# Two-layer graph network with routed experts and 30 recurrent steps

A Trainium2 kernel in raw Bass, and a series of changes to it. Each change is traced through the code, then its result is given.

The kernel runs as a series of blocks: the graph layers, an expert block over 33 tiles of 256 token slots, a standardising block and 30 recurrent steps. In each block every engine has its own program, and only semaphore counts order one engine against another. The expert block works two steps per loop trip with buffers picked by the parity `b`; weights and gathered tokens are split into a rounded high part by the Scalar engine and a remainder by the Vector engine, the hidden activations into both parts by the Vector engine, and the Tensor engine sums three products of the parts. The recurrent steps treat 26 row tiles as 13 groups of two. They pass through fixed slot lags on the four compute engines, with the count in each slot's wait computed from the slot number and the loop trip.

## The inputs

The reference program's inputs, by name, type and shape:

~~~text
x: float32 [3327, 256]
adj: float32 [3327, 3327]
L0_gnn_W: float32 [256, 256]
L0_ffn_Wg: float32 [8, 256]
L0_ffn_bg: float32 [8]
L0_ffn_W1: float32 [8, 1024, 256]
L0_ffn_b1: float32 [8, 1024]
L0_ffn_W2: float32 [8, 256, 1024]
L0_ffn_b2: float32 [8, 256]
L1_gnn_W: float32 [256, 256]
L1_gnn_b: float32 [256]
L1_ffn_ln_w: float32 [256]
L1_ffn_ln_b: float32 [256]
L1_ffn_W: float32 [256, 256]
L1_ffn_b: float32 [256]
~~~

## The kernel

This version passes the check below. Parts that the changes do not touch are left out, as marked.

~~~python
from contextlib import ExitStack
import concourse.bass as bass
from concourse import mybir
F32 = mybir.dt.float32
F32R = mybir.dt.float32r
U32 = mybir.dt.uint32
I32 = mybir.dt.int32
ALU = mybir.AluOpType
ACT = mybir.ActivationFunctionType
AX = mybir.AxisListType
P = 128
N = 3327
NT = (N + P - 1) // P
NPAD = NT * P
LAST = N - (NT - 1) * P
D = 256
KD = D // P
E = 8
H = 1024
HB = H // P
LN_EPS = 1e-5
STEPS = 30
PT = 3
PANEL = PT * P
PANELS = NT // PT
LT = NT - PANELS * PT
LPANEL = LT * P
CT = 2
CHUNKS = NT // CT
CW = CT * PANEL
LCW = CT * LPANEL
TW = 256
REG = ((N + TW - 1) // TW + 1) * TW
TILES = (2 * N + E * (TW - 1)) // TW
SLOTS = E * REG + (TILES + 1) * TW
ROWS = NPAD + TW
KMAX = (N + TW - 1) // TW
INITP = SLOTS // (2 * TW)
# ... lines 39 to 74 left out
def wait_apart(eng, sem, value, passed):
    eng.wait_ge(sem, value)
    eng.sem_inc(passed, 1)
def tensors(nc, stack):
    def sb(name, shape, dt=F32):
        return stack.enter_context(nc.sbuf_tensor(name, shape, dt))
    def ps(name, shape, dt=F32):
        return stack.enter_context(nc.psum_tensor(name, shape, dt))
    return sb, ps
def semaphores(nc, stack, tag):
# ... lines 85 to 89 left out
    def sem(name):
        held.append(nc.alloc_semaphore(f"{tag}_{name}"))
        return held[-1]
# ... lines 93 to 99 left out
        def _(pool):
            pool.memset(g.ident[:], 0.0)
            pool.memset(g.ones[:], 1.0)
            pool.memset(g.negones[:], -1.0)
            pool.memset(g.mhalf[:], -0.5).then_inc(filled, 1)
            pool.wait_ge(filled, 1)
            pool.affine_select(out=g.ident[:], in_=g.ident[:], compare_op=ALU.not_equal, fill=1.0, base=0,
                               pattern=[[-1, P]], channel_multiplier=1)
            pool.affine_select(out=g.before[:], in_=g.ones[:], compare_op=ALU.is_gt, fill=0.0, base=0,
                               pattern=[[1, P]], channel_multiplier=-1)
            pool.affine_select(out=g.valid[:], in_=g.ones[:], compare_op=ALU.is_ge, fill=0.0, base=LAST - 1,
                               pattern=[[0, P]], channel_multiplier=-1).then_inc(filled, 1)
            pool.wait_ge(filled, 2)
def support_block(nc, g, x_in, w0, adjt, adjl, sp_, route):
    with ExitStack() as ctx:
# ... lines 115 to 148 left out
        GROUPS = [(0, 4), (4, 8), (8, CHUNKS)]
        WHOLE = PANELS * PT
# ... lines 151 to 153 left out
        def _(sp):
            sp.dma_start(g.x[:], x_in.rearrange("(t p) d -> p t d", p=P)).then_inc(x_loaded, 16)
            sp.dma_start(w[:], w0.rearrange("(k p) n -> p k n", p=P)).then_inc(w_loaded, 16)
            with sp.Fori(0, PANELS) as p:
                for c in range(CHUNKS):
                    if c in (a for a, _ in GROUPS):
                        sp.wait_ge(chunks_used, p * 3 + group_of[c] + 1)
                    sp.dma_start(ring[:, c, :], adjt[bass.ds((p * CHUNKS + c) * P, P), :]).then_inc(chunk_loaded[c], 16)
            for c in range(CHUNKS):
                if c in (a for a, _ in GROUPS):
                    sp.wait_ge(chunks_used, PANELS * 3 + group_of[c] + 1)
                sp.dma_start(ring[:, c, 0:LCW], adjl[c * P:(c + 1) * P, :]).then_inc(chunk_loaded[c], 16)
            sp.wait_ge(filled, 2)
            sp.dma_start(route.xn_rows[NPAD:ROWS, :].rearrange("(t p) d -> p t d", p=P), zero[:]).then_inc(stored, 16)
            sp.dma_start(route.table.rearrange("(p m) c -> p m c", p=INITP),
                         init[:].rearrange("p a m c -> p (a m) c")).then_inc(stored, 16)
            sp.dma_start(route.wg_sb[:], route.wg.rearrange("(k p) e -> p k e", p=P)).then_inc(stored, 16)
            sp.dma_start(route.bg_sb[:], route.bg.broadcast_to([P, E])).then_inc(stored, 16)
            sp.wait_ge(stored, 64)
# ... lines 173 to 225 left out
        def _(pool):
            chain = Chain(pool, pchain)
            pool.iota(route.rev_i[:], [[-1, E]], base=E, channel_multiplier=0)
            pool.iota(route.reg_i[:], [[REG, E]], base=0, channel_multiplier=0)
            pool.iota(route.k_i[:], [[TW, KMAX]], base=0, channel_multiplier=0)
            pool.iota(route.t_i[:], [[1, TILES + 1]], base=0, channel_multiplier=0).then_inc(filled, 1)
            pool.iota(route.token[:], [[P, NT]], base=0, channel_multiplier=1)
            pool.iota(init[:, :, :, 0], [[0, 2], [1, TW]], base=NPAD, channel_multiplier=0)
            pool.memset(init[:, :, :, 1], 0)
            pool.memset(zero[:], 0.0).then_inc(filled, 1)
            pool.wait_ge(stats_done, 1)
            chain(pool.tensor_tensor(rstd[:], veps[:], g.mhalf[:, 0:NT], ALU.pow))
            chain(pool.tensor_tensor(shift[:], mv[:, :, 0], rstd[:], ALU.mult))
            pool.tensor_scalar(negshift[:], shift[:], -1.0, 0.0, ALU.mult, ALU.add).then_inc(norm_done, 1)
            for k, tiles in enumerate((slice(0, WHOLE), slice(WHOLE, NT))):
                pool.wait_ge(deg_done, k + 1)
                pool.tensor_tensor(g.dinv0[:, tiles], deg[:, tiles], g.mhalf[:, tiles], ALU.pow).then_inc(dinv_done, 1)
                pool.tensor_tensor(root[:, tiles], degc[:, tiles], g.mhalf[:, tiles], ALU.pow).then_inc(dinv_done, 1)
        @block.scalar
        def _(act):
            act.wait_ge(norm_done, 1)
            for t in range(NT + 1):
                if t < NT:
                    if t >= 2:
                        act.wait_ge(tr_done, t - 1)
                    act.activation(xn[:, t % 2, :], g.x[:, t, :], ACT.Identity, bias=negshift[:, t:t + 1],
                                   scale=rstd[:, t:t + 1]).then_inc(xn_done, 1)
                    act.wait_ge(tr_done, t + 1)
                    if t >= 2:
                        act.wait_ge(mm_done, t - 1)
                    act.activation(xnT[:, t % 2], psT[t % 2][:], ACT.Copy).then_inc(xnT_done, 1)
                if t >= 1:
                    act.wait_ge(mm_done, t)
                    act.activation(sp_[:, t - 1, :], psS[(t - 1) % 2][:], ACT.Copy).then_inc(sup_done, 1)
        @block.tensor
        def _(pe):
            pe.wait_ge(w_loaded, 16)
            for t in range(NT):
                pe.wait_ge(xn_done, t + 1)
                if t >= 2:
                    pe.wait_ge(xnT_done, t - 1)
                for k in range(KD):
                    last = pe.transpose(psT[t % 2][:, k, :], xn[:, t % 2, k * P:(k + 1) * P], g.ident[:])
                last.then_inc(tr_done, 1)
                pe.wait_ge(xnT_done, t + 1)
                if t >= 2:
                    pe.wait_ge(sup_done, t - 1)
                for k in range(KD):
                    last = pe.matmul(psS[t % 2][:], xnT[:, t % 2, k, :], w[:, k, :], start=(k == 0), stop=(k == KD - 1))
                last.then_inc(mm_done, 1)
            for t in range(NT):
                if t % PT == 0:
                    pe.wait_ge(colsum_done, t // PT + 2)
                last = pe.matmul(psD[:, t:t + 1], colsum[:, t * P:(t + 1) * P], g.ones[:, 0:1], start=True, stop=True)
                if t in (WHOLE - 1, NT - 1):
                    last.then_inc(deg_mm, 1)
def graph_block(nc, g, tag, adjt, adjl, s_row, dinv, column_scale, relu, hn, route=None):
    with ExitStack() as ctx:
        sb, ps = tensors(nc, ctx)
        sem = semaphores(nc, ctx, tag)
        SPLITS = 4
# ... lines 287 to 333 left out
        LINKS = 12 + 3 + 1 + PT + 1 + 4
# ... lines 335 to 385 left out
        def _(act):
# ... lines 387 to 424 left out
            def copy_turned(p, m):
                n = routed(m)
                act.wait_ge(hback, p)
                act.wait_ge(gate_done, p - 1)
                act.activation(hT[:, 0:n, :], psT[:, 0:n, D:2 * D], ACT.Copy).then_inc(hT_done, 1)
            def exponent(p, m):
                n = routed(m)
                act.wait_ge(exp_in, p - 1)
                act.activation(ex[:, 0:n], diff[:, 0:n], ACT.Exp).then_inc(exp_out, 1)
            def panel(p, m):
                if m == 0:
                    round_s(0)
                for c in range(CHUNKS):
                    w = width(m)
                    act.wait_ge(chunk_loaded[c], p * 16 + 16)
                    for q in range(CT):
# ... lines 441 to 443 left out
                        act.activation(hi[:, split_slot(m, j), 0:w], raw[:, c, q * w:(q + 1) * w],
                                       ACT.Copy).then_inc(hi_done, 1)
                    if m == 0 and c + 1 < CHUNKS:
                        round_s(c + 1)
# ... lines 448 to 469 left out
        def _(dve):
# ... lines 471 to 478 left out
            def rest_of_s(c):
                tiles = slice(c * CT, (c + 1) * CT)
                dve.wait_ge(sh_done, c + 1)
                dve.tensor_tensor(sl[:, tiles, :], s_row[:, tiles, :], sh[:, tiles, :].bitcast(F32),
                                  ALU.subtract).then_inc(sl_done, 1)
            def add_s(p, m):
                n, tiles = rows(p, m)
                if m >= 2:
                    dve.wait_ge(act_done, p - 1)
                dve.tensor_copy(dscale[:, 0:n], dinv[:, tiles]).then_inc(dscale_done, 1)
                dve.wait_ge(tr_done, p)
                if m == 1:
                    dve.wait_ge(s_done, CHUNKS)
                dve.tensor_tensor(plus_s[:, 0:n, :], psT[:, 0:n, 0:D], s_row[:, tiles, :], ALU.add).then_inc(add_done, 1)
            def add_to_x(p, m):
                n, tiles = rows(p, m)
                dve.wait_ge(act_done, p)
                dve.tensor_tensor(g.x[:, tiles, :], g.x[:, tiles, :], delta[:, 0:n, :], ALU.add).then_inc(x_done, 1)
            def statistics(p, m):
                n, tiles = rows(p, m)
# ... lines 499 to 506 left out
            def aggregate(p, m):
                n, _ = rows(p, m)
                if m >= 2:
                    dve.wait_ge(shift_done, p - 1)
                wait_apart(dve, st_done, p, passed)
                for t in range(n):
# ... lines 513 to 542 left out
            def choose(p, m):
                n = routed(m)
                dve.tensor_tensor(diff[:, 0:n], best[1][:, 0:n], best[0][:, 0:n], ALU.subtract).then_inc(exp_in, 1)
                last = dve.tensor_tensor(chosen[:, 0:n, :], hot[0][:, 0:n, :], hot[1][:, 0:n, :], ALU.add)
                if m == PANELS + 2:
# ... lines 548 to 619 left out
            def panel(p, m):
# ... lines 621 to 624 left out
                for c in range(CHUNKS):
                    w = width(m)
                    for q in range(CT):
# ... lines 628 to 630 left out
                        dve.tensor_tensor(lo[:, b, 0:w], raw[:, c, q * w:(q + 1) * w], hi[:, b, 0:w].bitcast(F32),
                                          ALU.subtract).then_inc(lo_done, 1)
                    if m == 0 and c + 2 < CHUNKS:
                        scale_s(c + 2)
# ... lines 635 to 666 left out
        def _(pool):
            def scale_and_shift(p, m):
                n, _ = rows(p, m)
                wait_apart(pool, aggr_done, p, passed)
                pool.tensor_scalar(veps[:, 0:n], mv[:, 0:n, 1], 1.0, LN_EPS, ALU.mult, ALU.add).then_inc(eps_done, 1)
                if m >= 2:
                    pool.wait_ge(hn_done, p - 1)
                pool.wait_ge(eps_done, p)
                pool.tensor_tensor(rstd[:, 0:n], veps[:, 0:n], g.mhalf[:, 0:n], ALU.pow).then_inc(rstd_done, 1)
                pool.wait_ge(rstd_done, p)
                pool.tensor_tensor(mr[:, 0:n], mv[:, 0:n, 0], rstd[:, 0:n], ALU.mult).then_inc(mr_done, 1)
                wait_apart(pool, mr_done, p, passed)
                pool.tensor_scalar(shift[:, 0:n], mr[:, 0:n], -1.0, 0.0, ALU.mult, ALU.add).then_inc(shift_done, 1)
            def scatter(p, m):
                n = routed(m)
# ... lines 682 to 700 left out
        def _(pe):
# ... lines 702 to 729 left out
            def rank(p, m):
# ... lines 731 to 733 left out
                pe.matmul(psR[:, 1, 0:n * E], g.before[:], flat, start=True, stop=True)
                pe.matmul(psR[:, 2, 0:n * E], g.ones[:], flat, start=True, stop=True).then_inc(rank_done, 1)
            def finish(p, m):
                if m == PANELS + 1:
# ... lines 738 to 770 left out
def experts_block(nc, g, wall, b1, b2, xn_rows, x_rows, table, sched):
    with ExitStack() as ctx:
        sb, ps = tensors(nc, ctx)
        sem = semaphores(nc, ctx, "moe")
        HALF = TW // P
        W1 = KD * H
        CHW = 512
        NCH = W1 // CHW
        w1raw = sb("moe_w1raw", [P, 2, W1])
        w2raw = sb("moe_w2raw", [P, 2, W1])
        wh = sb("moe_wh", [P, 2, W1], F32R)
        wl = sb("moe_wl", [P, 2, W1], F32R)
        vh = sb("moe_vh", [P, 2, W1], F32R)
        vl = sb("moe_vl", [P, 2, W1], F32R)
        b1s = sb("moe_b1", [P, 2, HB])
        b2s = sb("moe_b2", [P, 2, D])
        meta = sb("moe_meta", [P, 2, HALF, 2], U32)
        meta2 = sb("moe_meta2", [P, 2, HALF, 2], U32)
        xg = sb("moe_xg", [P, 2, HALF, D])
        xh = sb("moe_xh", [P, KD, TW], F32R)
        xl = sb("moe_xl", [P, KD, TW], F32R)
        hr = sb("moe_hr", [P, HB, TW])
        hh = sb("moe_hh", [P, HB, TW], F32R)
        hl = sb("moe_hl", [P, HB, TW], F32R)
        zero = sb("moe_zero", [(ROWS - NPAD) // 4, D])
        yb = sb("moe_yb", [P, 2, HALF, D])
        y = sb("moe_y", [P, 2, HALF, D])
        psX = ps("moe_psX", [P, KD, TW])
        psH = [ps(f"moe_psH{k}", [P, 2, TW]) for k in range(HB // 2)]
        psY = [ps(f"moe_psY{k}", [P, HALF, D]) for k in range(2)]
        w1_loaded = [sem(f"w1_loaded{b}") for b in range(2)]
        w2_loaded = [sem(f"w2_loaded{b}") for b in range(2)]
        small_loaded = [sem(f"small_loaded{k}") for k in range(2)]
        meta_loaded = [sem(f"meta_loaded{k}") for k in range(2)]
        gathered = [sem(f"gathered{k}") for k in range(2)]
        wh_done = sem("wh_done")
        wl_done = sem("wl_done")
        vh_done = sem("vh_done")
        vl_done = sem("vl_done")
        hh_done = sem("hh_done")
        hl_done = sem("hl_done")
        turned = sem("turned")
        xh_done, xl_done = sem("xh_done"), sem("xl_done")
        l1_done = sem("l1_done")
        relu_done = sem("relu_done")
        l2_done = sem("l2_done")
        yb_done = sem("yb_done")
        y_done = sem("y_done")
        copied = sem("copied")
        added = [sem(f"added{k}") for k in range(2)]
        zeroed = sem("zeroed")
        issued = sem("issued")
        passed = sem("passed")
        pairs = HB // 2
        block = ctx.enter_context(nc.Block())
        def expert(sp, t):
            return sp.value_load(sched[0:1, 1, bass.ds(t, 1)] if not isinstance(t, int) else sched[0:1, 1, t:t + 1],
                                 min_val=0, max_val=E - 1)
        def load_first(sp, t, b):
            e = expert(sp, t)
            sp.dma_start(w1raw[:, b, :], wall[bass.ds(e * P, P), 0:W1]).then_inc(w1_loaded[b], 16)
        def load_second(sp, t, b):
            e = expert(sp, t)
            sp.dma_start(w2raw[:, b, :], wall[bass.ds(e * P, P), W1:2 * W1]).then_inc(w2_loaded[b], 16)
        def load_small(sp, t, b):
            e = expert(sp, t)
# ... lines 837 to 844 left out
        def _(sp):
# ... lines 846 to 853 left out
            def ahead(t, b, weights=True, small=True, metas=True):
# ... lines 855 to 859 left out
                if weights:
                    wait_apart(sp, wl_done, t * NCH + 2 * NCH, passed)
                    load_first(sp, t + 3, o)
                if small:
                    sp.wait_ge(relu_done, t * HB + 2 * HB)
                    wait_apart(sp, yb_done, t + 3, passed)
                    load_small(sp, t + 2, b)
                if weights:
                    wait_apart(sp, vl_done, t * NCH + 2 * NCH, passed)
                    load_second(sp, t + 3, o)
            ahead(-1, 1, small=False)
            with sp.Fori(0, (TILES - 3) // 2) as i:
                for b in range(2):
                    ahead(i * 2 + b, b)
            t = TILES - 3
            ahead(t, t % 2, weights=False)
        @block.gpsimd
        def _(pool):
# ... lines 878 to 891 left out
            pool.sem_inc(issued, 1)
            def step(t, i, b, ahead=True):
                o = 1 - b
                if ahead:
                    pool.wait_ge(turned, t + 1)
                    gather(t + 2, b, i + 1)
                    pool.wait_ge(gathered[o], i * 32 + (32 if b == 0 else 64))
                    pool.sem_inc(issued, 1)
                wait_apart(pool, yb_done, t + 3, passed)
                wait_apart(pool, added[b], i * 32 + 32, passed)
                for h in range(HALF):
                    last = pool.tensor_scalar(y[:, b, h, :], yb[:, b, h, :], meta2[:, b, h, 1:2].bitcast(F32), 0.0,
                                              ALU.mult, ALU.add)
                last.then_inc(y_done, 1)
                pool.wait_ge(y_done, t + 3)
                wait_apart(pool, added[o], i * 32 + (32 if b == 0 else 64), passed)
                for h in range(HALF):
                    pool.indirect_dma_start(x_rows, bass.IndirectOffsetOnAxis(ap=meta2[:, b, h, 0:1], axis=0),
                                            y[:, b, h, :], None, compute_op=ALU.add).then_inc(added[b], 16)
# ... lines 911 to 914 left out
            pool.wait_ge(added[0], 32 * (TILES // 2 + 1) + 32)
            pool.wait_ge(added[1], 32 * (TILES // 2) + 32)
            pool.wait_ge(gathered[1], 32 * (TILES // 2 + 1))
        def split_high(act, c, b):
            cols = slice(c * CHW, (c + 1) * CHW)
            act.activation(wh[:, b, cols], w1raw[:, b, cols], ACT.Copy).then_inc(wh_done, 1)
        def split_high2(act, c, b):
            cols = slice(c * CHW, (c + 1) * CHW)
            act.activation(vh[:, b, cols], w2raw[:, b, cols], ACT.Copy).then_inc(vh_done, 1)
        @block.scalar
        def _(act):
            act.wait_ge(w1_loaded[0], 16)
            for c in range(NCH):
                split_high(act, c, 0)
            act.wait_ge(turned, 1)
            act.activation(xh[:], psX[:], ACT.Copy).then_inc(xh_done, 1)
            act.wait_ge(w2_loaded[0], 16)
            for c in range(NCH):
                split_high2(act, c, 0)
            def step(t, i, b, ahead=True):
                o = 1 - b
                for hb in range(HB):
                    if hb == 0:
                        act.wait_ge(small_loaded[b], i * 32 + 32)
                    act.wait_ge(l1_done, t * HB + hb // 2 * 2 + 2)
                    act.wait_ge(hl_done, t * pairs + hb // 2 + 1)
                    act.activation(hr[:, hb, :], psH[hb // 2][:, hb % 2, :], ACT.Relu,
                                   bias=b1s[:, b, hb:hb + 1]).then_inc(relu_done, 1)
                    if ahead and hb % 2 == 1:
                        if hb == 1:
                            act.wait_ge(w1_loaded[o], i * 16 + (16 if b == 0 else 32))
                        split_high(act, hb // 2, o)
                if ahead:
                    act.wait_ge(turned, t + 2)
                    act.activation(xh[:], psX[:], ACT.Copy).then_inc(xh_done, 1)
                    act.wait_ge(w2_loaded[o], i * 16 + (16 if b == 0 else 32))
                    act.wait_ge(l2_done, t + 1)
                    for c in range(NCH):
                        split_high2(act, c, o)
            with act.Fori(0, TILES // 2) as i:
                for b in range(2):
                    step(i * 2 + b, i, b)
            step(TILES - 1, TILES // 2, 0, ahead=False)
        @block.vector
        def _(dve):
            dve.sem_inc(yb_done, 2)
            dve.sem_inc(relu_done, HB)
            dve.sem_inc(y_done, 2)
            dve.sem_inc(hl_done, pairs)
            def split_low2(c, b):
                cols = slice(c * CHW, (c + 1) * CHW)
                dve.tensor_tensor(vl[:, b, cols], w2raw[:, b, cols], vh[:, b, cols].bitcast(F32),
                                  ALU.subtract).then_inc(vl_done, 1)
            def split_low(c, b):
                cols = slice(c * CHW, (c + 1) * CHW)
                dve.tensor_tensor(wl[:, b, cols], w1raw[:, b, cols], wh[:, b, cols].bitcast(F32),
                                  ALU.subtract).then_inc(wl_done, 1)
            for c in range(NCH):
                dve.wait_ge(wh_done, c + 1)
                split_low(c, 0)
            dve.wait_ge(xh_done, 1)
            dve.tensor_tensor(xl[:], psX[:], xh[:].bitcast(F32), ALU.subtract).then_inc(xl_done, 1)
            dve.wait_ge(meta_loaded[0], 16)
            dve.tensor_copy(meta2[:, 0], meta[:, 0]).then_inc(copied, 1)
            def step(t, i, b, ahead=True):
                o = 1 - b
                for k in range(pairs):
                    dve.wait_ge(vh_done, t * NCH + k + 1)
                    split_low2(k, b)
                    blocks = slice(2 * k, 2 * k + 2)
                    dve.wait_ge(relu_done, t * HB + 2 * k + 2 + HB)
                    if k == 0:
                        dve.wait_ge(l2_done, t + 1)
                    dve.tensor_copy(hh[:, blocks, :], hr[:, blocks, :]).then_inc(hh_done, 1)
                    dve.wait_ge(hh_done, t * pairs + k + 1)
                    dve.tensor_tensor(hl[:, blocks, :], hr[:, blocks, :], hh[:, blocks, :].bitcast(F32),
                                      ALU.subtract).then_inc(hl_done, 1)
                if ahead:
                    for k in range(NCH):
                        dve.wait_ge(wh_done, t * NCH + NCH + k + 1)
                        split_low(k, o)
                    dve.wait_ge(xh_done, t + 2)
                    dve.tensor_tensor(xl[:], psX[:], xh[:].bitcast(F32), ALU.subtract).then_inc(xl_done, 1)
                    dve.wait_ge(meta_loaded[o], i * 16 + (16 if b == 0 else 32))
                    dve.wait_ge(added[o], i * 32 + (32 if b == 0 else 64))
                    dve.tensor_copy(meta2[:, o], meta[:, o]).then_inc(copied, 1)
                dve.wait_ge(l2_done, t + 2)
                dve.wait_ge(small_loaded[b], i * 32 + 32)
                dve.wait_ge(y_done, t + 1)
                dve.tensor_tensor(yb[:, b], psY[b][:], b2s[:, b, :].unsqueeze(1).broadcast_to([P, HALF, D]),
                                  ALU.add).then_inc(yb_done, 1)
# ... lines 1006 to 1010 left out
        def _(pe):
            pe.sem_inc(l2_done, 1)
            def turn(b):
                for h in range(HALF):
                    for k in range(KD):
                        last = pe.transpose(psX[:, k, h * P:(h + 1) * P], xg[:, b, h, k * P:(k + 1) * P], g.ident[:])
                last.then_inc(turned, 1)
            pe.wait_ge(gathered[0], 32)
            turn(0)
            def step(t, i, b, ahead=True):
                o = 1 - b
                pe.wait_ge(xl_done, t + 1)
                pe.wait_ge(wl_done, t * NCH + NCH)
                for hb in range(HB):
                    if hb % 2 == 0:
                        pe.wait_ge(relu_done, t * HB + hb + 2)
                    n = 0
                    for k in range(KD):
                        cols = slice(k * H + hb * P, k * H + (hb + 1) * P)
                        for w, x in ((wh, xh), (wh, xl), (wl, xh)):
                            last = pe.matmul(psH[hb // 2][:, hb % 2, :], w[:, b, cols], x[:, k, :],
                                             start=(n == 0), stop=(n == 3 * KD - 1))
                            n += 1
                    last.then_inc(l1_done, 1)
                if ahead:
                    pe.wait_ge(gathered[o], i * 32 + (32 if b == 0 else 64))
                    turn(o)
                pe.wait_ge(yb_done, t + 1)
                for hb in range(HB):
                    if hb % 2 == 0:
                        pe.wait_ge(vl_done, t * NCH + hb // 2 + 1)
                        pe.wait_ge(hl_done, t * pairs + hb // 2 + 1 + pairs)
                    for h in range(HALF):
                        rows = slice(h * P, (h + 1) * P)
                        w2 = slice(hb * D, (hb + 1) * D)
                        for m, (hx, w) in enumerate(((hh, vh), (hh, vl), (hl, vh))):
                            last = pe.matmul(psY[b][:, h, :], hx[:, hb, rows], w[:, b, w2],
                                             start=(hb == 0 and h == 0 and m == 0), stop=(hb == HB - 1 and m == 2),
                                             skip_group_check=True)
                last.then_inc(l2_done, 1)
            with pe.Fori(0, TILES // 2) as i:
                for b in range(2):
                    step(i * 2 + b, i, b)
            step(TILES - 1, TILES // 2, 0, ahead=False)
def standardise_block(nc, g, x_rows, w1, b1, z, scale):
    with ExitStack() as ctx:
        sb, ps = tensors(nc, ctx)
        sem = semaphores(nc, ctx, "std")
        Q = 2
        G = NT // Q
        LOADS = ((0, 6), (6, 14), (14, 20), (20, NT))
        B = 3
# ... lines 1063 to 1101 left out
        def _(sp):
            rows = x_rows[0:NPAD, :].rearrange("(t p) d -> p t d", p=P)
            for k, (first, end) in enumerate(LOADS):
                sp.dma_start(g.x[:, first:end, :], rows[:, first:end, :]).then_inc(x_loaded[k], 16)
                if k == 0:
                    sp.dma_start(w[:], w1.rearrange("(k p) n -> p k n", p=P)).then_inc(w_loaded, 16)
                    sp.dma_start(b[:], b1.broadcast_to([P, D])).then_inc(w_loaded, 16)
        @block.vector
        def _(dve):
            def statistics(k):
# ... lines 1112 to 1120 left out
                dve.wait_ge(aggr_done, k + 1)
                dve.tensor_scalar(veps[:, first:end], mv[:, first:end, 1], LN_EPS, None, ALU.add).then_inc(eps_done, 1)
            statistics(0)
            statistics(1)
# ... lines 1125 to 1135 left out
            for k in range(G):
                dve.tensor_tensor(z[:, group(k), :], z[:, group(k), :], mean[:].unsqueeze(1).broadcast_to([P, Q, D]),
                                  ALU.subtract).then_inc(zc_done, 1)
            dve.wait_ge(var_mm, G)
            dve.tensor_copy(squares[:], psM[0:1, :]).then_inc(squares_done, 1)
# ... lines 1141 to 1152 left out
        def _(pool):
            def scale_and_shift(k):
                first, end = LOADS[k]
                part = slice(first, end)
                pool.wait_ge(eps_done, k + 1)
                pool.tensor_tensor(rstd[:, part], veps[:, part], g.mhalf[:, part], ALU.pow).then_inc(rstd_done, 1)
                pool.wait_ge(rstd_done, k + 1)
                pool.tensor_tensor(shift[:, part], mv[:, part, 0], rstd[:, part], ALU.mult).then_inc(shift_done, 1)
                pool.wait_ge(shift_done, k + 1)
                pool.tensor_scalar(negshift[:, part], shift[:, part], -1.0, 0.0, ALU.mult, ALU.add).then_inc(norm_done, 1)
            for k in range(len(LOADS)):
                scale_and_shift(k)
            for k in range(1, G - 1):
                pool.wait_ge(z_done, k + 1)
                if k >= 2:
                    pool.wait_ge(total_done, k - 1)
                pool.tensor_tensor(total[:], z[:, group(0), :] if k == 1 else total[:], z[:, group(k), :],
                                   ALU.add).then_inc(total_done, 1)
            pool.wait_ge(var_done, 1)
            pool.tensor_tensor(std[:], var[:], half[:], ALU.pow).then_inc(root_done, 1)
        @block.scalar
        def _(act):
            for k in range(G + 1):
                if k < G:
                    if k == 0 or load_of(k) != load_of(k - 1):
                        act.wait_ge(norm_done, load_of(k) + 1)
                    if k >= B:
                        act.wait_ge(tr_done, k - B + 1)
                    for q in range(Q):
                        t = k * Q + q
                        last = act.activation(xn[:, k % B, q, :], g.x[:, t, :], ACT.Identity, bias=negshift[:, t:t + 1],
                                              scale=rstd[:, t:t + 1])
                    last.then_inc(xn_done, 1)
                if k >= 1:
                    act.wait_ge(tr_done, k)
                    if k > B:
                        act.wait_ge(mm_done, k - B)
                    act.activation(xnT[:, (k - 1) % B], psT[(k - 1) % B][:], ACT.Copy).then_inc(xnT_done, 1)
            for k in range(G):
                act.wait_ge(zc_done, k + 1)
                if k >= B:
                    act.wait_ge(var_mm, k - B + 1)
                act.activation(sq[:, k % B], z[:, group(k), :], ACT.Square).then_inc(sq_done, 1)
        @block.tensor
        def _(pe):
            pe.wait_ge(w_loaded, 32)
            AHEAD = 2
# ... lines 1200 to 1241 left out
def steps_block(nc, g, wt_in, lw_in, lb_in, b_in, h0, out):
    with ExitStack() as ctx:
        sb, ps = tensors(nc, ctx)
        sem = semaphores(nc, ctx, "ffn")
        Q = 2
        G = NT // Q
        W = Q * D
        BODY = 4
        R = 4
        FOUR_PASS = (1, 4, 7, 10)
        BY_ACT = (1, 2, 4, 5, 7, 8, 10, 11)
        wt = sb("ffn_wt", [P, KD, D])
        lw = sb("ffn_lw", [P, KD])
        lb = sb("ffn_lb", [P, KD])
        bias = sb("ffn_bias", [1, D])
        wlw = sb("ffn_wlw", [P, KD, D])
# ... lines 1258 to 1261 left out
        vT = sb("ffn_vT", [P, R, Q * KD, P])
        vTh = sb("ffn_vTh", [P, R, Q * KD, P], F32R)
        vTl = sb("ffn_vTl", [P, R, Q * KD, P], F32R)
        th = sb("ffn_th", [P, R, W])
        u = sb("ffn_u", [P, R, W])
        stats = sb("ffn_stats", [P, NT, 6])
        mv = sb("ffn_mv", [P, NT, 2])
        veps = sb("ffn_veps", [P, NT])
        rstd = sb("ffn_rstd", [P, NT])
        mr = sb("ffn_mr", [P, NT])
        shift = sb("ffn_shift", [P, NT])
        vn = sb("ffn_vn", [P, NT, D])
        warm = sb("ffn_warm", [P, 1])
        psT = [ps(f"ffn_psT{k}", [P, Q * KD, P]) for k in range(R)]
        psH = [ps(f"ffn_psH{k}", [P, W]) for k in range(R)]
        psW = psT[0][:, 0:Q, :]
        loaded, wprep, delta_done, w_ready = sem("loaded"), sem("wprep"), sem("delta"), sem("w_ready")
# ... lines 1279 to 1286 left out
        ALL = STEPS * G
        END = (STEPS + 1) * G
        LOW, MM, TANH, U, SILU, STATS, SHIFT, NORM = 1, 3, 4, 4, 5, 6, 7, 9
        block = ctx.enter_context(nc.Block())
        def run(eng, slot):
# ... lines 1292 to 1294 left out
                for k in range(BODY * G):
                    slot(i * (BODY * G) + (2 * G + k), 2 * G + k, i)
            for n in range(STEPS * G, END + NORM):
                slot(n, n, 0)
        def tiles(m):
            return slice(m % G * Q, m % G * Q + Q)
        def chained(m, lag):
            return 0 <= m - lag < ALL
        def split(m):
            return m % G not in FOUR_PASS
        def lows(rounds, m):
            return rounds * (BODY * (G - len(FOUR_PASS))) + len([k for k in range(G, m + 1) if split(k)])
        def by_act(rounds, m):
            return rounds * (BODY * len(BY_ACT)) + len([k for k in range(m + 1) if k % G in BY_ACT])
        @block.sync
        def _(sp):
            sp.dma_start(wt[:], wt_in.rearrange("(k p) n -> p k n", p=P)).then_inc(loaded, 16)
            sp.dma_start(lw[:], lw_in).then_inc(loaded, 16)
            sp.dma_start(lb[:], lb_in).then_inc(loaded, 16)
            sp.dma_start(bias[:], b_in).then_inc(loaded, 16)
            for k in range(G):
                sp.wait_ge(summed, k + 1)
                rows = out[k * Q * P:(k + 1) * Q * P, :] if k < G - 1 else out[k * Q * P:k * Q * P + P, :]
                n = Q if k < G - 1 else 1
                sp.dma_start(rows.rearrange("(q p) d -> p q d", p=P), vn[:, k * Q:k * Q + n, :]).then_inc(stored, 16)
            sp.dma_start(out[(NT - 1) * P:N, :], vn[0:LAST, NT - 1, :]).then_inc(stored, 16)
            sp.wait_ge(stored, (G + 1) * 16)
        @block.tensor
        def _(pe):
# ... lines 1324 to 1327 left out
            for k in range(KD):
                pe.matmul(delta, g.negones[:], wlw[:, k, :], start=False, stop=False)
            pe.matmul(delta, g.ones[0:1, :], bias[0:1, :], start=False, stop=True).then_inc(delta_done, 1)
            pe.wait_ge(w_ready, 3 * KD)
            def slot(n, m, rounds):
                if m < G:
                    if m >= R:
# ... lines 1335 to 1340 left out
                if m < END:
                    gr = m % G
                    pe.wait_ge(vn_done, n - G + 1)
                    if gr in BY_ACT:
                        pe.wait_ge(vn2_done, by_act(rounds, m - G))
                    if m - R >= G:
                        pe.wait_ge(copied, n - R - G + 1)
                        if split(m - R):
                            pe.wait_ge(lo_done, lows(rounds, m - R))
                    for q in range(Q):
                        for k in range(KD):
# ... lines 1352 to 1354 left out
                if G <= m - MM < END:
# ... lines 1356 to 1360 left out
                    if split(w):
                        pe.wait_ge(lo_done, lows(rounds, w))
                        pairs = ((vTh, w2h), (vTh, w2l), (vTl, w2h))
                    else:
# ... lines 1365 to 1374 left out
        def _(act):
            act.wait_ge(w_ready, KD)
            for k in range(KD):
                act.activation(w2h[:, k, :], w2[:, k, :], ACT.Copy).then_inc(w_ready, 1)
            act.activation(warm[:], w2[:, 0, 0:1], ACT.Silu)
            def slot(n, m, rounds):
                if G <= m < END:
                    act.wait_ge(turned, n - G + 1)
                    if m - R >= 0:
                        act.wait_ge(mm_done, n - R + 1)
                    to = vTh if split(m) else vT
                    act.activation(to[:, m % R], psT[m % R][:], ACT.Copy).then_inc(copied, 1)
                if chained(m, TANH):
                    a = (m - TANH) % R
                    act.wait_ge(mm_done, n - TANH + 1)
                    if m - TANH >= R:
                        act.wait_ge(u_done, n - TANH - R + 1)
                    act.activation(th[:, a], psH[a][:], ACT.Tanh).then_inc(th_done, 1)
                if chained(m, SILU):
                    act.wait_ge(u_done, n - SILU + 1)
                    act.activation(vn[:, tiles(m - SILU)].rearrange("p q d -> p (q d)"), u[:, (m - SILU) % R],
                                   ACT.Silu).then_inc(v_done, 1)
                if chained(m, NORM) and (m - NORM) % G in BY_ACT:
                    t = (m - NORM) % G * Q + 1
                    act.wait_ge(shift_done, n - NORM + 1)
                    act.activation(vn[:, t, :], vn[:, t, :], ACT.Identity, scale=rstd[:, t:t + 1],
                                   bias=shift[:, t:t + 1]).then_inc(vn2_done, 1)
            run(act, slot)
        @block.vector
        def _(dve):
            dve.wait_ge(loaded, 64)
            for k in range(KD):
                dve.tensor_scalar(wlw[:, k, :], wt[:, k, :], lw[:, k:k + 1], None, ALU.mult).then_inc(wlw_done, 1)
# ... lines 1408 to 1415 left out
            for k in range(KD):
                dve.tensor_tensor(w2l[:, k, :], w2[:, k, :], w2h[:, k, :].bitcast(F32), ALU.subtract).then_inc(w_ready, 1)
            def slot(n, m, rounds):
                if chained(m, STATS):
                    dve.wait_ge(v_done, n - STATS + 1)
                    for q in range(Q):
                        t = (m - STATS) % G * Q + q
                        last = dve.bn_stats(stats[:, t, :], vn[:, t, :])
                    last.then_inc(st_done, 1)
                if G <= m - LOW < END and split(m - LOW):
                    w = m - LOW
                    dve.wait_ge(copied, n - LOW - G + 1)
                    dve.tensor_tensor(vTl[:, w % R], psT[w % R][:], vTh[:, w % R].bitcast(F32),
                                      ALU.subtract).then_inc(lo_done, 1)
                if chained(m, U):
                    a = (m - U) % R
# ... lines 1432 to 1434 left out
                    dve.scalar_tensor_tensor(out=u[:, a], in0=th[:, a], scalar=0.01, in1=psH[a][:],
                                             op0=ALU.mult, op1=ALU.add).then_inc(u_done, 1)
                if chained(m, STATS):
                    wait_apart(dve, st_done, n - STATS + 1, passed)
                    for q in range(Q):
                        t = (m - STATS) % G * Q + q
                        last = dve.bn_aggr(mv[:, t, :], stats[:, t, :])
                    last.then_inc(aggr_done, 1)
                if ALL <= m - U < END:
                    dve.wait_ge(mm_done, n - U + 1)
                    dve.tensor_tensor(vn[:, tiles(m - U), :], g.x[:, tiles(m - U), :],
                                      psH[(m - U) % R][:].rearrange("p (q d) -> p q d", q=Q),
                                      ALU.add).then_inc(summed, 1)
            run(dve, slot)
        @block.gpsimd
        def _(pool):
            def slot(n, m, rounds):
                if chained(m, STATS):
                    q = tiles(m - STATS)
                    wait_apart(pool, aggr_done, n - STATS + 1, passed)
                    pool.tensor_scalar(veps[:, q], mv[:, q, 1], 1.0, LN_EPS, ALU.mult, ALU.add).then_inc(eps_done, 1)
                if chained(m, SHIFT):
                    q = tiles(m - SHIFT)
                    pool.wait_ge(rstd_done, n - SHIFT + 1)
                    pool.tensor_tensor(mr[:, q], mv[:, q, 0], rstd[:, q], ALU.mult).then_inc(mr_done, 1)
                if chained(m, NORM):
                    wait_apart(pool, shift_done, n - NORM + 1, passed)
                    for q in range(1 if (m - NORM) % G in BY_ACT else Q):
                        t = (m - NORM) % G * Q + q
                        last = pool.tensor_scalar(vn[:, t, :], vn[:, t, :], rstd[:, t:t + 1], shift[:, t:t + 1],
                                                  ALU.mult, ALU.add)
                    last.then_inc(vn_done, 1)
                if chained(m, STATS):
                    q = tiles(m - STATS)
                    pool.wait_ge(eps_done, n - STATS + 1)
                    pool.tensor_tensor(rstd[:, q], veps[:, q], g.mhalf[:, 0:Q], ALU.pow).then_inc(rstd_done, 1)
                if chained(m, SHIFT):
                    q = tiles(m - SHIFT)
                    wait_apart(pool, mr_done, n - SHIFT + 1, passed)
                    pool.tensor_scalar(shift[:, q], mr[:, q], -1.0, 1.0, ALU.mult, ALU.add).then_inc(shift_done, 1)
            run(pool, slot)
def two_layer_graph_network(nc, x, adjt, adjl, w0, wg, bg, wall, eb1, eb2, w1, b1, ffw, lw, lb, fb, out):
    xn_rows = nc.dram_tensor("xn_rows", (ROWS, D), F32, kind="Internal").ap()
    x_rows = nc.dram_tensor("x_rows", (ROWS, D), F32, kind="Internal").ap()
    table = nc.dram_tensor("slot_table", (SLOTS, 2), U32, kind="Internal").ap()
# ... lines 1480 to 1499 left out
def kernel(x, adj, L0_gnn_W, L0_ffn_Wg, L0_ffn_bg, L0_ffn_W1, L0_ffn_b1, L0_ffn_W2, L0_ffn_b2, L1_gnn_W, L1_gnn_b,
# ... lines 1501 to 1524 left out
    aps = {k: nc.dram_tensor(f"in_{k}", a.shape, mybir.dt.from_np(a.dtype), kind="ExternalInput").ap()
           for k, a in arrays.items()}
    out = nc.dram_tensor("out", (N, D), F32, kind="ExternalOutput").ap()
# ... lines 1528 to 1531 left out
~~~

## The check

Each version is built for the chip and then run in the instruction-level simulator with its race detector on. The run must end, and the outputs must be finite and agree with the reference within bounds. A version can fail by a data race (a PSUM bank conflict among them), a semaphore race, a deadlock, NaN or inf, wrong values, a read of memory that it has not written, or a refusal by the build. The simulator fills memory that was never written with NaN and refuses most reads of bytes that still belong to an earlier tile.

## Change 1, to the kernel above

~~~diff
--- before.py
+++ after.py
@@ -822,6 +822,7 @@
         issued = sem("issued")
         passed = sem("passed")
         pairs = HB // 2
+        ORDER = (0, 2, 1, 3)
         block = ctx.enter_context(nc.Block())
         def expert(sp, t):
             return sp.value_load(sched[0:1, 1, bass.ds(t, 1)] if not isinstance(t, int) else sched[0:1, 1, t:t + 1],
@@ -924,7 +925,7 @@
         @block.scalar
         def _(act):
             act.wait_ge(w1_loaded[0], 16)
-            for c in range(NCH):
+            for c in ORDER:
                 split_high(act, c, 0)
             act.wait_ge(turned, 1)
             act.activation(xh[:], psX[:], ACT.Copy).then_inc(xh_done, 1)
@@ -943,7 +944,7 @@
                     if ahead and hb % 2 == 1:
                         if hb == 1:
                             act.wait_ge(w1_loaded[o], i * 16 + (16 if b == 0 else 32))
-                        split_high(act, hb // 2, o)
+                        split_high(act, ORDER[hb // 2], o)
                 if ahead:
                     act.wait_ge(turned, t + 2)
                     act.activation(xh[:], psX[:], ACT.Copy).then_inc(xh_done, 1)
@@ -969,8 +970,8 @@
                 cols = slice(c * CHW, (c + 1) * CHW)
                 dve.tensor_tensor(wl[:, b, cols], w1raw[:, b, cols], wh[:, b, cols].bitcast(F32),
                                   ALU.subtract).then_inc(wl_done, 1)
-            for c in range(NCH):
-                dve.wait_ge(wh_done, c + 1)
+            for k, c in enumerate(ORDER):
+                dve.wait_ge(wh_done, k + 1)
                 split_low(c, 0)
             dve.wait_ge(xh_done, 1)
             dve.tensor_tensor(xl[:], psX[:], xh[:].bitcast(F32), ALU.subtract).then_inc(xl_done, 1)
@@ -990,11 +991,11 @@
                     dve.tensor_tensor(hl[:, blocks, :], hr[:, blocks, :], hh[:, blocks, :].bitcast(F32),
                                       ALU.subtract).then_inc(hl_done, 1)
                 if ahead:
-                    for k in range(NCH):
-                        dve.wait_ge(wh_done, t * NCH + NCH + k + 1)
-                        split_low(k, o)
                     dve.wait_ge(xh_done, t + 2)
                     dve.tensor_tensor(xl[:], psX[:], xh[:].bitcast(F32), ALU.subtract).then_inc(xl_done, 1)
+                    for k, c in enumerate(ORDER):
+                        dve.wait_ge(wh_done, t * NCH + NCH + k + 1)
+                        split_low(c, o)
                     dve.wait_ge(meta_loaded[o], i * 16 + (16 if b == 0 else 32))
                     dve.wait_ge(added[o], i * 32 + (32 if b == 0 else 64))
                     dve.tensor_copy(meta2[:, o], meta[:, o]).then_inc(copied, 1)
@@ -1020,8 +1021,9 @@
             def step(t, i, b, ahead=True):
                 o = 1 - b
                 pe.wait_ge(xl_done, t + 1)
-                pe.wait_ge(wl_done, t * NCH + NCH)
                 for hb in range(HB):
+                    if hb % (HB // 2) == 0:
+                        pe.wait_ge(wl_done, t * NCH + (2 if hb == 0 else NCH))
                     if hb % 2 == 0:
                         pe.wait_ge(relu_done, t * HB + hb + 2)
                     n = 0
@@ -1248,7 +1250,7 @@
         W = Q * D
         BODY = 4
         R = 4
-        FOUR_PASS = (1, 4, 7, 10)
+        FOUR_PASS = (3, 9)
         BY_ACT = (1, 2, 4, 5, 7, 8, 10, 11)
         wt = sb("ffn_wt", [P, KD, D])
         lw = sb("ffn_lw", [P, KD])
@@ -1265,11 +1267,11 @@
         th = sb("ffn_th", [P, R, W])
         u = sb("ffn_u", [P, R, W])
         stats = sb("ffn_stats", [P, NT, 6])
-        mv = sb("ffn_mv", [P, NT, 2])
-        veps = sb("ffn_veps", [P, NT])
-        rstd = sb("ffn_rstd", [P, NT])
-        mr = sb("ffn_mr", [P, NT])
-        shift = sb("ffn_shift", [P, NT])
+        mv = sb("ffn_mv", [P, 2 * NT, 2])
+        veps = sb("ffn_veps", [P, 2 * NT])
+        rstd = sb("ffn_rstd", [P, 2 * NT])
+        mr = sb("ffn_mr", [P, 2 * NT])
+        shift = sb("ffn_shift", [P, 2 * NT])
         vn = sb("ffn_vn", [P, NT, D])
         warm = sb("ffn_warm", [P, 1])
         psT = [ps(f"ffn_psT{k}", [P, Q * KD, P]) for k in range(R)]
@@ -1298,6 +1300,14 @@
                 slot(n, n, 0)
         def tiles(m):
             return slice(m % G * Q, m % G * Q + Q)
+        def column(m):
+            return m % (2 * G) * Q
+        def pair(m):
+            return slice(column(m - 1), column(m - 1) + 2 * Q)
+        def pairs(rounds, m):
+            return rounds * (BODY * G // 2) + m // 2 + 1
+        def closes(m, lag):
+            return chained(m, lag) and (m - lag) % 2 == 1
         def chained(m, lag):
             return 0 <= m - lag < ALL
         def split(m):
~~~

The change splits the experts' first-layer weight chunks in `ORDER`, starts layer one on a partial `wl_done` count, moves the `xl` split earlier, alters `FOUR_PASS` and widens the step statistics buffers. Two things are to be checked: whether the first two chunks of `ORDER` hold every `wh` and `wl` column that blocks 0 to 3 read, and whether `lows` still counts `lo_done` exactly.

`W1` is 2048 and `CHW` 512, so `wh` and `wl` have four chunks per parity. Block `hb` reads columns `k * H + hb * P` onward for `k` 0 and 1, so blocks 0 to 3 read 0–511 and 1024–1535: chunks 0 and 2, the first two of `ORDER`. Scalar issues its splits in `ORDER`, and Vector waits for the matching `wh_done` before splitting the same chunk. So `wl_done` at `t * NCH + 2` covers those chunks, high and low; block 4 waits for all four.

The moved `xl` split waits for `xh_done` at `t + 2`. That copy needs `turned` at `t + 2`, posted behind step `t`'s first layer, and the Trainium skill's TensorE page has matmuls complete in program order. The old `xl` has been read, and nothing there needs step `t + 1`'s `wl_done`.

`split` is now false at residues 3 and 9, so Vector adds 11 to `lo_done` per 13 groups. A trip of 52 groups adds 44, and `lows` multiplies `rounds` by `4 * (13 - 2)`, also 44, then counts split groups from 13 to `m`. The counts match exactly.

Verdict: it passes the check.

Result: the version passed the check.

## Change 2, on top of change 1

~~~diff
--- before.py
+++ after.py
@@ -1406,9 +1406,10 @@
                                    ACT.Silu).then_inc(v_done, 1)
                 if chained(m, NORM) and (m - NORM) % G in BY_ACT:
                     t = (m - NORM) % G * Q + 1
-                    act.wait_ge(shift_done, n - NORM + 1)
-                    act.activation(vn[:, t, :], vn[:, t, :], ACT.Identity, scale=rstd[:, t:t + 1],
-                                   bias=shift[:, t:t + 1]).then_inc(vn2_done, 1)
+                    s = column(m - NORM) + 1
+                    act.wait_ge(shift_done, pairs(rounds, m - NORM))
+                    act.activation(vn[:, t, :], vn[:, t, :], ACT.Identity, scale=rstd[:, s:s + 1],
+                                   bias=shift[:, s:s + 1]).then_inc(vn2_done, 1)
             run(act, slot)
         @block.vector
         def _(dve):
@@ -1448,7 +1449,7 @@
                     wait_apart(dve, st_done, n - STATS + 1, passed)
                     for q in range(Q):
                         t = (m - STATS) % G * Q + q
-                        last = dve.bn_aggr(mv[:, t, :], stats[:, t, :])
+                        last = dve.bn_aggr(mv[:, column(m - STATS) + q, :], stats[:, t, :])
                     last.then_inc(aggr_done, 1)
                 if ALL <= m - U < END:
                     dve.wait_ge(mm_done, n - U + 1)
@@ -1459,28 +1460,29 @@
         @block.gpsimd
         def _(pool):
             def slot(n, m, rounds):
-                if chained(m, STATS):
-                    q = tiles(m - STATS)
+                if closes(m, STATS):
+                    q = pair(m - STATS)
                     wait_apart(pool, aggr_done, n - STATS + 1, passed)
                     pool.tensor_scalar(veps[:, q], mv[:, q, 1], 1.0, LN_EPS, ALU.mult, ALU.add).then_inc(eps_done, 1)
-                if chained(m, SHIFT):
-                    q = tiles(m - SHIFT)
-                    pool.wait_ge(rstd_done, n - SHIFT + 1)
+                if closes(m, SHIFT):
+                    q = pair(m - SHIFT)
+                    pool.wait_ge(rstd_done, pairs(rounds, m - SHIFT))
                     pool.tensor_tensor(mr[:, q], mv[:, q, 0], rstd[:, q], ALU.mult).then_inc(mr_done, 1)
                 if chained(m, NORM):
-                    wait_apart(pool, shift_done, n - NORM + 1, passed)
+                    wait_apart(pool, shift_done, pairs(rounds, m - NORM), passed)
                     for q in range(1 if (m - NORM) % G in BY_ACT else Q):
                         t = (m - NORM) % G * Q + q
-                        last = pool.tensor_scalar(vn[:, t, :], vn[:, t, :], rstd[:, t:t + 1], shift[:, t:t + 1],
+                        s = column(m - NORM) + q
+                        last = pool.tensor_scalar(vn[:, t, :], vn[:, t, :], rstd[:, s:s + 1], shift[:, s:s + 1],
                                                   ALU.mult, ALU.add)
                     last.then_inc(vn_done, 1)
-                if chained(m, STATS):
-                    q = tiles(m - STATS)
-                    pool.wait_ge(eps_done, n - STATS + 1)
-                    pool.tensor_tensor(rstd[:, q], veps[:, q], g.mhalf[:, 0:Q], ALU.pow).then_inc(rstd_done, 1)
-                if chained(m, SHIFT):
-                    q = tiles(m - SHIFT)
-                    wait_apart(pool, mr_done, n - SHIFT + 1, passed)
+                if closes(m, STATS):
+                    q = pair(m - STATS)
+                    pool.wait_ge(eps_done, pairs(rounds, m - STATS))
+                    pool.tensor_tensor(rstd[:, q], veps[:, q], g.mhalf[:, 0:2 * Q], ALU.pow).then_inc(rstd_done, 1)
+                if closes(m, SHIFT):
+                    q = pair(m - SHIFT)
+                    wait_apart(pool, mr_done, pairs(rounds, m - SHIFT), passed)
                     pool.tensor_scalar(shift[:, q], mr[:, q], -1.0, 1.0, ALU.mult, ALU.add).then_inc(shift_done, 1)
             run(pool, slot)
 def two_layer_graph_network(nc, x, adjt, adjl, w0, wg, bg, wall, eb1, eb2, w1, b1, ffw, lw, lb, fb, out):
~~~

The change makes the step loop's Pool engine compute `veps`, `rstd`, `mr` and `shift` for two groups at a time, in columns given by `column` and `pair`. Two things are to be checked: whether each `pairs(rounds, ...)` wait names the increment that covers its group, in prologue, loop and tail, and whether `shift` for an even group is issued before its `NORM` waits for it.

`pairs` gives `rounds * 26 + m // 2 + 1`, and one loop trip is `BODY * G`, 52 groups or 26 pairs. Group `a` is `m - lag + 52 * rounds`, so the value is `a // 2 + 1`, the increment of its own pair. With `rounds` 0 this is the plain count. `ALL` is 390, so group 389 closes the last pair. 52 is even and a multiple of 26, so parity and `column` agree in every trip. Waiting for the odd group's `aggr_done` covers the even group, counted earlier.

For an odd group `a`, Pool issues `veps` and `rstd` in slot `a + 6`, then `mr` and `shift` in slot `a + 7`. The even partner `a - 1` reaches `NORM` in slot `a + 8`, one slot after its `shift`; `a` follows in slot `a + 9`. Pool never waits for an instruction behind it in its own program.

A column returns after 26 groups. Before that, Tensor's turn of a group waits for `vn_done` of the group 13 earlier, which Pool issues behind the old column's `mr` and `shift`. Scalar's `NORM` of the old group stands in front of the `SILU` that raises `v_done` for the new one. The highest column is 51, inside `2 * NT`.

Verdict: it passes the check.

Result: the version passed the check.

## Change 3, on top of change 2

~~~diff
--- before.py
+++ after.py
@@ -929,22 +929,18 @@
                 split_high(act, c, 0)
             act.wait_ge(turned, 1)
             act.activation(xh[:], psX[:], ACT.Copy).then_inc(xh_done, 1)
-            act.wait_ge(w2_loaded[0], 16)
-            for c in range(NCH):
-                split_high2(act, c, 0)
             def step(t, i, b, ahead=True):
                 o = 1 - b
                 for hb in range(HB):
                     if hb == 0:
                         act.wait_ge(small_loaded[b], i * 32 + 32)
                     act.wait_ge(l1_done, t * HB + hb // 2 * 2 + 2)
-                    act.wait_ge(hl_done, t * pairs + hb // 2 + 1)
                     act.activation(hr[:, hb, :], psH[hb // 2][:, hb % 2, :], ACT.Relu,
                                    bias=b1s[:, b, hb:hb + 1]).then_inc(relu_done, 1)
                     if ahead and hb % 2 == 1:
                         if hb == 1:
                             act.wait_ge(w1_loaded[o], i * 16 + (16 if b == 0 else 32))
-                        split_high(act, ORDER[hb // 2], o)
+                        split_high(act, hb // 2, o)
                 if ahead:
                     act.wait_ge(turned, t + 2)
                     act.activation(xh[:], psX[:], ACT.Copy).then_inc(xh_done, 1)
~~~

The change removes the Scalar engine's prologue `split_high2` calls and its `hl_done` wait before `Relu`, and issues the in-step `split_high` calls in plain index order. Two things are to be checked: whether `vh_done` reaches the counts the Vector engine awaits before `split_low2`, and whether each `wh_done` count guarantees that the `wh` chunk `split_low` then reads has been written.

The deleted prologue loop was the only writer of `vh[:, 0]` ahead of step 0. The `split_high2` loop inside `step` remains, and in step 0 it has `o` at 1. Scalar passes its `Relu` work, the `xh` copy and `l2_done` at 1, which Tensor's initial increment supplies. It then writes `vh[:, 1]` and raises `vh_done` to 4.

Vector's step 0 waits for `vh_done` at `0 * NCH + 0 + 1`, so an increment for parity 1 releases it. `split_low2(0, 0)` then reads `vh[:, 0, 0:512]`, which this block has not written; those bytes hold NaN or still belong to an earlier tile. The same instruction also reads `w2raw[:, 0]` with the wait for `w2_loaded[0]` at 16 gone, but `vh` is unwritten even when that load has landed.

In the step, Scalar now splits chunks 0, 1, 2, 3 while Vector takes 0, 2, 1, 3. At `k` 1 the `wh_done` count alone covers chunks 0 and 1, not 2. `dve.wait_ge(xh_done, t + 2)` stands in front, on a copy queued behind all four splits. The fault met is the `vh` read.

Verdict: it reads memory that it has not written, or goes out of bounds.

Result: the version read memory that it had not written, or went out of bounds.

~~~text
RuntimeError: Attempt to read data for sbuf tensor moe_vh (id: 102) accessed memory that's potentially conflicting with
  - g0_sl (line 80, 
~~~
